# Shifted-window transformer block: layer norm, windowed attention and GELU MLP

A Trainium2 kernel in raw Bass, and a series of changes to it. Each change is traced through the code, then its result is given.

The kernel works on 64 units of 16 windows (784 tokens) and keeps the residual of every unit in `xres`. An attention phase runs a software pipeline over steps `t`, in which each engine handles stages of several neighbouring units; operands are split into f16 high and low parts, and score operands are regrouped by DMAs from the sync engine. An MLP phase then runs a second pipeline: hidden values go to banks 0 to 5, pass through Gelu, and the second product collects in `banks[6]`. Buffers alternate by the parity of the unit. Each engine follows its own queue, and counted semaphores order what crosses engines.

## The inputs

The reference program's inputs, by name, type and shape:

~~~text
x: float32 [16, 56, 56, 48]
L0_conv_norm1_g: float32 [48]
L0_conv_norm1_b: float32 [48]
L0_conv_qkv_w: float32 [48, 144]
L0_conv_qkv_b: float32 [144]
L0_conv_rpb_table: float32 [169, 6]
L0_conv_proj_w: float32 [48, 48]
L0_conv_proj_b: float32 [48]
L0_conv_norm2_g: float32 [48]
L0_conv_norm2_b: float32 [48]
L0_conv_fc1_w: float32 [48, 192]
L0_conv_fc1_b: float32 [192]
L0_conv_fc2_w: float32 [192, 48]
L0_conv_fc2_b: float32 [48]
~~~

## The kernel

This version passes the check below. Parts that the changes do not touch are left out, as marked.

~~~python
import numpy as np
import concourse.bass as bass
from concourse import mybir
from contextlib import ExitStack
B, H, W, C = 16, 56, 56, 48
WS, SS, NH = 7, 3, 6
N = WS * WS
HD = C // NH
HID = 4 * C
NWX = W // WS
EPS = 1e-5
UW = 16
UNITS = B * (H // WS) * NWX // UW
EDGE = UNITS - UNITS // (H // WS)
TOK = UW * N
CH = 7
PT = TOK // CH
HALF = TOK // 2
PAIRS = UW // 2
G, HP = 2, 3
GP = 64
AP_ = GP + N
FULL = 128
KQ = 32
KD = HP * HD
MROW = KQ + KD
HEADS = HP * G
LOW = HD * HEADS
ROWS = LOW + HD * HEADS
TROW = ROWS
HL = 2 * C + 1
COLS = HP * N
CP = HD + 1
SX, SWT = 4096.0, 64.0
SQ = 16.0
SB = SQ * SQ
SM = 4096.0
SV = 64.0
SO = 256.0
LOGP = 8 * float(np.log(2.0))
WQ = 0
WK = FULL
WV = 2 * FULL
WF1 = WV + C
WF1B = WF1 + FULL
WP = WF1B + 2 * FULL
WCOLS = WP + C
HTOK = 4 * PT
GW = HTOK + FULL - PT
TLAG = 3
PLAG = 5
def exists(u):
    return not isinstance(u, int) or 0 <= u < UNITS
def done(u):
    return min(max(u + 1, 0), UNITS) if isinstance(u, int) else u + 1
def wait(engine, semaphore, value):
    if not (isinstance(value, int) and value <= 0):
        engine.wait_ge(semaphore, value)
def t_pair(t, slot):
    return (t - 1, slot - TLAG) if slot >= TLAG else (t - 2, slot - TLAG + PAIRS)
def v_pair(t, slot):
    return (t - 1, slot - PLAG) if slot >= PLAG else (t - 2, slot - PLAG + PAIRS)
def blocks_of(u, par):
    return 8 * HP * (u - par) + 16 * HP
def lin_at(t, k):
    if not isinstance(t, int):
        return 6 * t + 1 + k
    return (4 * done(t) + (min(k, 4) if exists(t + 1) else 0) + done(t - 4) + (1 if k > 4 and exists(t - 3) else 0)
            + done(t - 1) + (1 if k > 5 and exists(t) else 0))
def swin_block_kernel(nc, x, weights, gains, shifts, w2, b2, rpb, headrow_d, grow_d, maskt, ident, onescol, out):
    f32, f16 = mybir.dt.float32, mybir.dt.float16
    ALU, ACT, AX = mybir.AluOpType, mybir.ActivationFunctionType, mybir.AxisListType
    ctx = ExitStack()
    with ctx:
        def sb(name, shape, dt, within=ctx):
            return within.enter_context(nc.sbuf_tensor(name, shape, dt))
        def sem(name):
            return ctx.enter_context(nc.semaphore(name))
        xres = sb("xres", [PT, UNITS, CH * C], f32)
        nmean = sb("nmean", [PT, CH], f32)
        xc = [sb(f"xc{i}", [PT, CH, C], f32) for i in range(2)]
        sq = sb("sq", [PT, CH, C], f32)
        ssum = sb("ssum", [PT, CH], f32)
        sqsum = sb("sqsum", [PT, CH], f32)
        var = sb("var", [PT, CH], f32)
        rstd = sb("rstd", [PT, CH], f32)
        mhalf = sb("mhalf", [PT, CH], f32)
        xn = sb("xn", [PT, CH, C], f32)
        xtok = sb("xtok", [PT, CH, FULL], f16)
        wh = sb("wh", [HL, WCOLS], f16)
        wl = sb("wl", [HL, WCOLS], f16)
        w2h = sb("w2h", [128, 3, C], f16)
        w2l = sb("w2l", [128, 3, C], f16)
        b2t = sb("b2t", [PT, C], f32)
        idt = sb("idt", [FULL, FULL], f16)
        banks = [ctx.enter_context(nc.psum_tensor(f"bank{i}", [128, 512], f32)) for i in range(7)]
        psT = ctx.enter_context(nc.psum_tensor("psT", [128, 1024], f16))
        lin, sc, st, po = banks[0], banks[1:3], banks[3:5], banks[5:7]
        s_x = [sem(f"x_loaded{i}") for i in range(2)]
        s_const = sem("constants_loaded")
        s_prep = sem("weights_prepared")
        s_prep_p = sem("shift_products")
        s_link = sem("preparation_chain")
        s_sum = sem("sums_ready")
# ... lines 105 to 111 left out
        s_xhi = sem("x_high_ready")
        s_xlo = sem("x_low_ready")
        s_xtp = sem("x_transposed")
        s_xT = sem("xT_ready")
        s_lin = sem("lin_full")
        s_linfree = sem("lin_free")
        s_high = sem("qk_high_ready")
        s_vhigh = sem("v_high_ready")
        s_sb = sem("score_operands_ready")
        s_tb = [sem(f"tscore_operands_ready{i}") for i in range(2)]
        s_qg = sem("q_blocks_ready")
        s_kg = sem("k_blocks_ready")
        s_vz = sem("v_blocks_cleared")
        s_s = sem("scores_full")
        s_max = sem("rowmax_ready")
        s_m16 = sem("m16_ready")
        s_mtp = sem("m_transposed")
        s_mT = sem("mT_ready")
        s_mrow = sem("m_rows_written")
# ... lines 131 to 135 left out
        s_norm = sem("attention_normalized")
        s_ohi = sem("o_high_ready")
        s_olo = sem("o_low_ready")
        s_otp = sem("o_transposed")
        s_OT = sem("OT_ready")
        s_pads = sem("mlp_pads_ready")
        s_h = sem("hidden_full")
        s_g = sem("gelu_ready")
        s_gl = sem("gelu_low_ready")
        s_x1b = sem("x1_with_bias")
        s_y = sem("y_full")
        s_yo = sem("y_ready")
        s_store = [sem(f"stored{i}") for i in range(2)]
        NCONST = 16 * 10
        def x_of(u):
            return xres[:, bass.ds(u, 1), :].rearrange("p u (c n) -> p (u c) n", n=C)
        def ln_sum(dve, u):
            nc.vector.tensor_reduce(ssum[:, :], x_of(u), AX.X, ALU.add).then_inc(s_sum, 1)
        def ln_mean(dve, n):
            dve.wait_ge(s_sum, n)
            nc.vector.tensor_scalar(nmean[:, :], ssum[:, :], -1.0 / C, None, ALU.mult).then_inc(s_mean, 1)
        def ln_centre(pool, u, par, n):
            wait(pool, s_xn, n - 2)
            pool.wait_ge(s_mean, n)
            nc.gpsimd.tensor_tensor(xc[par][:, :, :], x_of(u), nmean[:, :].unsqueeze(2).to_broadcast([PT, CH, C]),
                                    ALU.add).then_inc(s_xc, 1)
        def ln_square(act, par, n):
            wait(act, s_sqsum, n - 1)
            act.wait_ge(s_xc, n)
            nc.scalar.activation(sq[:, :, :], xc[par][:, :, :], ACT.Square).then_inc(s_sq, 1)
        def ln_sum_squares(dve, n):
            dve.wait_ge(s_sq, n)
            wait(dve, s_var, n - 1)
            nc.vector.tensor_reduce(sqsum[:, :], sq[:, :, :], AX.X, ALU.add).then_inc(s_sqsum, 1)
        def ln_variance(dve, n):
            dve.wait_ge(s_sqsum, n)
            nc.vector.tensor_scalar(var[:, :], sqsum[:, :], 1.0 / C, EPS, ALU.mult, ALU.add).then_inc(s_var, 1)
        def ln_rsqrt(pool, n):
            wait(pool, s_xn, n - 1)
            pool.wait_ge(s_var, n)
            nc.gpsimd.tensor_tensor(rstd[:, :], var[:, :], mhalf[:, :], ALU.pow).then_inc(s_pow, 1)
        def ln_scale(pool, par, n):
            wait(pool, s_xlo, n - 1)
            pool.wait_ge(s_pow, n + 1)
            nc.gpsimd.tensor_tensor(xn[:, :, :], xc[par][:, :, :], rstd[:, :].unsqueeze(2).to_broadcast([PT, CH, C]),
                                    ALU.mult).then_inc(s_xn, 1)
        def ln_high(act, n):
            act.wait_ge(s_xn, n)
            wait(act, s_xtp, n - 1)
            nc.scalar.activation(xtok[:, :, 0:C], xn[:, :, :], ACT.Copy, scale=SX).then_inc(s_xhi, 1)
        def ln_low(dve, n):
            dve.wait_ge(s_xhi, n)
            nc.vector.scalar_tensor_tensor(xtok[:, :, C:2 * C], xn[:, :, :], SX, xtok[:, :, 0:C],
                                           ALU.mult, ALU.subtract).then_inc(s_xlo, 1)
        def x_transposes(pe, n):
            pe.wait_ge(s_xlo, n)
            for c in range(CH):
                i = nc.tensor.transpose(psT[:, c * PT:(c + 1) * PT], xtok[:, c, :], idt[0:PT, 0:PT])
            i.then_inc(s_xtp, 1)
        actx = ExitStack()
        ctx.enter_context(actx)
        def sba(name, shape, dt):
            return sb(name, shape, dt, actx)
# ... lines 199 to 211 left out
        QAB = [sba(f"QAB{i}", [FULL, 2, UW, GP], f16) for i in range(2)]
        KA = [sba(f"KA{i}", [FULL, UW, GP], f16) for i in range(2)]
        KM = sba("KM", [FULL, UW, N], f16)
# ... lines 215 to 229 left out
        OT = sba("OT", [HL, TOK + FULL - PT], f16)
        def v_src(w, g):
            return lin[w * GP:w * GP + N, 0:PAIRS * C].rearrange("p (a g d) -> p a g d", g=G, d=HD)[:, :, g, :]
        def v_dst(V, par, w, g):
            return V[par][g * GP:g * GP + N, w, :, :, g * CP:g * CP + HD].rearrange("p a h d -> p (a h) d")
        def attention_phase(e, step, prepare):
            step(-2, 0, False)
            if prepare:
                prepare()
            for t in range(-1, 3):
                step(t, t % 2, False)
            with e.Fori(3, EDGE - 2, 2) as i:
                step(i, 1, False)
                step(i + 1, 0, False)
            for t in range(EDGE - 1, EDGE + 2):
                step(t, t % 2, False)
            with e.Fori(EDGE + 2, UNITS - 3, 2) as i:
                step(i, 0, True)
                step(i + 1, 1, True)
            for t in range(UNITS - 2, UNITS + 3):
                step(t, t % 2, True)
        def wrapped(u, late):
            return u >= EDGE if isinstance(u, int) else late
        block = actx.enter_context(nc.Block())
        @block.sync
        def _(sp):
            def load(u, par):
                wait(sp, s_x[par], 8 * (u - par))
                sp.dma_start(xres[:, bass.ds(u, 1), :], x[bass.ds(u, 1), :, :].rearrange("u p n -> p u n")).then_inc(s_x[par], 16)
            for u in range(2):
                load(u, u % 2)
            for dst, src in ((w32, weights), (gain, gains), (shift, shifts), (idt, ident),  (w2f, w2), (b2t, b2),
                             (rpb32[0:PT], rpb[0:PT]), (rpb32[PT:AP_], rpb[PT:AP_]),
                             (mask32[0:PT], maskt[0:PT]), (mask32[PT:AP_], maskt[PT:AP_])):
                sp.dma_start(dst[:] if dst in (w32, gain, shift, idt, w2f, b2t) else dst, src).then_inc(s_const, 16)
            load(2, 0)
            def step(t, par, late):
                new = 1 - par
                if exists(t + 5) and not late:
                    load(t + 5, 1 - par)
                if isinstance(t, int) and t == EDGE + 1:
                    load(t + 6, par)
                if exists(t - 1):
                    sp.wait_ge(s_mT, done(t - 1))
                    for g in range(G):
                        sp.dma_start(Qh[new][TROW + g:TROW + g + 1, 1, :, :, 0:N].rearrange("o a w n -> o (a w) n"),
                                     mT[:, g * GP:g * GP + N]).then_inc(s_mrow, 16)
                if exists(t + 1):
                    sp.wait_ge(s_linfree, lin_at(t, 1) + 1)
                    for hp in range(HP):
                        sp.dma_start(KAh[new][hp:ROWS:HP, hp, :, :], KA[new][hp:ROWS:HP, :, :]).then_inc(s_sb, 16)
                if exists(t):
                    wait(sp, s_st, PAIRS * done(t - 2))
                    if not exists(t + 1):
                        sp.wait_ge(s_linfree, lin_at(t - 1, 3) + 1)
                    for hp in range(HP):
                        sp.dma_start(Qh[par][hp:ROWS:HP, :, hp, :, :], QAB[par][hp:ROWS:HP, :, :, :]).then_inc(s_tb[par], 16)
            attention_phase(sp, step, None)
        @block.gpsimd
        def _(pool):
            nc.gpsimd.memset(mhalf[:, :], -0.5).then_inc(s_pow, 1)
            pool.wait_ge(s_pow, 1)
            def step(t, par, late):
                def low(u, p):
                    pool.wait_ge(s_exp, PAIRS * u + p + 1)
                    nc.gpsimd.tensor_tensor(pl[p % 4][:, :, :, 0:N].rearrange("p a w n -> p w a n"), p32[p % 4][:, :, :, :],
                                            ph[p % 4][:, :, :, 0:N].rearrange("p a w n -> p w a n"),
                                            ALU.subtract).then_inc(s_pl, 1)
                for s in range(PAIRS):
                    u, p = t_pair(t, s)
                    if exists(u):
                        low(u, p)
                    if exists(t + 2):
                        if s == 1:
                            ln_centre(pool, t + 2, par, t + 3)
                        if s == 3:
                            ln_rsqrt(pool, t + 3)
                        if s == 4:
                            ln_scale(pool, par, t + 3)
            def prepare():
                pool.wait_ge(s_prep, 1)
            attention_phase(pool, step, prepare)
        @block.scalar
        def _(act):
            def step(t, par, late):
                def qk_high(j):
                    new, piece = 1 - par, slice(8 * (j % 2), 8 * (j % 2) + 8)
                    src = lin[:, 0:HALF].rearrange("p (w n) -> p w n", n=N)
                    act.wait_ge(s_lin, lin_at(t, j) + 1)
                    if j < 2:
                        wait(act, s_linfree, lin_at(t - 1, j) + 1 if exists(t) else 0)
                        nc.scalar.activation(KM[:, piece, :], src, ACT.Copy, scale=lorow[:, 0:1]).then_inc(s_high, 1)
                    else:
                        if j == 2:
                            wait(act, s_qg, done(t))
                            if exists(t - 1):
                                act.wait_ge(s_tb[new], blocks_of(t - 1, new))
                            wait(act, s_sb, 16 * HP * done(t - 1))
                        nc.scalar.activation(QAB[new][:, 0, piece, 0:N], src, ACT.Copy,
                                             scale=SQ / (SX * SWT)).then_inc(s_high, 1)
                def v_high():
                    act.wait_ge(s_lin, lin_at(t, 5) + 1)
                    wait(act, s_pv, PAIRS * done(t - 2))
                    for w in range(2):
                        for g in range(G):
                            i = nc.scalar.activation(v_dst(Vh, par, w, g), v_src(w, g), ACT.Copy, scale=SV / (SX * SWT))
                    i.then_inc(s_vhigh, 1)
                def exp(u, p):
                    act.wait_ge(s_st, PAIRS * u + p + 1)
                    wait(act, s_pv, PAIRS * u + p - 3)
                    src = st[p % 2][0:AP_, 0:2 * COLS].rearrange("p (w a n) -> p w a n", w=2, n=N)
                    nc.scalar.activation(ph[p % 4][:, :, :, 0:N].rearrange("p a w n -> p w a n"), src, ACT.Exp,
                                         scale=1.0 / SB)
                    nc.scalar.activation(p32[p % 4][:, :, :, :], src, ACT.Exp, scale=1.0 / SB).then_inc(s_exp, 1)
                for s in range(PAIRS):
                    if exists(t + 1) and 1 <= s < 5:
                        qk_high(s - 1)
                    if exists(t + 2) and s == 6:
                        ln_high(act, t + 3)
                    if exists(t) and s == 6:
                        v_high()
                    u, p = t_pair(t, s)
                    if exists(u):
                        exp(u, p)
                    if exists(t - 3) and s == 1:
                        act.wait_ge(s_otp, done(t - 3))
                        nc.scalar.activation(OT[:, 0:TOK].rearrange("p (w n) -> p w n", n=N),
                                             psT[0:HL, :].rearrange("p (w n) -> p w n", n=GP)[:, :, 0:N],
                                             ACT.Copy).then_inc(s_OT, 1)
                    if exists(t + 2) and s == 2:
                        ln_square(act, par, t + 3)
                    if exists(t - 2) and s == 6:
                        act.wait_ge(s_norm, 2 * done(t - 2))
                        nc.scalar.activation(otok[:, :, 0:C], on[:, :, :], ACT.Copy).then_inc(s_ohi, 1)
                    if exists(t + 2) and s == 7:
                        act.wait_ge(s_xtp, done(t + 2))
                        nc.scalar.activation(xT[par][:, :, 0:N], psT[0:HL, 0:TOK].rearrange("p (w n) -> p w n", n=N),
                                             ACT.Copy).then_inc(s_xT, 1)
            def prepare():
                act.wait_ge(s_prep, 1)
            attention_phase(act, step, prepare)
        @block.tensor
        def _(pe):
            pe.wait_ge(s_const, NCONST)
            nc.tensor.matmul(banks[0][0:HL, 0:WF1], shift[:, 0, :], w32[0:C, 0:WF1], start=True, stop=True).then_inc(s_prep_p, 1)
            nc.tensor.matmul(banks[1][0:HL, 0:WP - WF1], shift[:, 1, :], w32[0:C, WF1:WP], start=True, stop=True)\
              .then_inc(s_prep_p, 1)
            def step(t, par, late):
                def lin_free(k):
                    wait(pe, s_linfree, lin_at(t, k))
                def qk_piece(j):
                    col = (WK, WQ)[j // 2]
                    if j == 0:
                        pe.wait_ge(s_xT, done(t + 1))
                    lin_free(j)
                    tok = xT[1 - par][:, 8 * (j % 2):8 * (j % 2) + 8, 0:N]
                    nc.tensor.matmul(lin[:, 0:HALF], wh[:, col:col + FULL], tok, start=True, stop=False)
                    nc.tensor.matmul(lin[:, 0:HALF], wl[:, col:col + FULL], tok, start=False, stop=True).then_inc(s_lin, 1)
                def v_piece():
                    lin_free(5)
                    for p in range(PAIRS):
                        tok = xT[par][:, 2 * p:2 * p + 2, :].rearrange("p w n -> p (w n)")
                        dst = lin[:, p * C:(p + 1) * C]
                        nc.tensor.matmul(dst, tok, wh[:, WV:WV + C], start=True, stop=False)
                        i = nc.tensor.matmul(dst, tok, wl[:, WV:WV + C], start=False, stop=True)
                    i.then_inc(s_lin, 1)
                def bias_pair(bank, table, in_last_strip, p, start):
                    kind = 2 * in_last_strip
                    if p % 4 == 3:
                        src = table[:, kind:kind + 2, :]
                    else:
                        src = table[:, kind:kind + 1, :].to_broadcast([AP_, 2, COLS])
                    nc.tensor.matmul(bank[:, 0:2 * COLS].rearrange("p (w n) -> p w n", w=2), idt[0:AP_, :], src,
                                     start=start, stop=False, skip_group_check=True)
                def scores(u, upar, p):
                    bank = sc[p % 2]
                    if p == 0:
                        pe.wait_ge(s_sb, 16 * HP * done(u))
                        pe.wait_ge(s_qg, done(u))
                    wait(pe, s_max, PAIRS * u + p - 1)
                    bias_pair(bank, bs_h, wrapped(u, late), p, True)
                    for w in range(2):
                        i = nc.tensor.matmul(bank[:, w * COLS:(w + 1) * COLS],
                                             QAg[upar][:, 2 * p + w, :, :].rearrange("p g n -> p (g n)"),
                                             KAh[upar][:, :, 2 * p + w, 0:N], start=False, stop=True, skip_group_check=True)
                    i.then_inc(s_s, 1)
                def t_scores(u, upar, p):
                    bank = st[p % 2]
                    if p == 0:
                        pe.wait_ge(s_tb[upar], blocks_of(u, upar))
                        pe.wait_ge(s_kg, done(u))
                        pe.wait_ge(s_mrow, 16 * G * done(u))
                    wait(pe, s_exp, PAIRS * u + p - 1)
                    bias_pair(bank, bt_h, wrapped(u, late), p, True)
                    bias_pair(bank, bt_l, wrapped(u, late), p, False)
                    for w in range(2):
                        for level in range(2):
                            i = nc.tensor.matmul(bank[:, w * COLS:(w + 1) * COLS],
                                                 KAg[upar][:, 2 * p + w, :, :].rearrange("p g n -> p (g n)"),
                                                 Qh[upar][:, level, :, 2 * p + w, 0:N], start=False, stop=True, skip_group_check=True)
                    i.then_inc(s_st, 1)
                def pv(u, upar, p):
                    pe.wait_ge(s_pl, PAIRS * u + p + 1)
                    if p == 0:
                        pe.wait_ge(s_linfree, lin_at(t, 0))
                    if p % 4 == 0:
                        wait(pe, s_norm, 2 * (u - 1) + p // 4 + 1)
                    for hp in range(HP):
                        at = (p % 4 * HP + hp) * 2 * G * CP
                        dst = po[p // 4][:, at:at + 2 * G * CP].rearrange("p (w n) -> p w n", w=2)
                        for k, (pr, v) in enumerate(((ph, Vh), (ph, Vl), (pl, Vh))):
                            i = nc.tensor.matmul(dst, pr[p % 4][:, hp, :, :].rearrange("p w n -> p (w n)"),
                                                 v[upar][:, :, p, hp, :], start=(k == 0), stop=(k == 2))
                    i.then_inc(s_pv, 1)
                for s in range(PAIRS):
                    u, p = t_pair(t, s)
                    if exists(u):
                        t_scores(u, 1 - par if s >= TLAG else par, p)
                    if s + 1 < PAIRS and exists(t):
                        scores(t, par, s + 1)
                    if s + 1 == PAIRS and exists(t + 1):
                        scores(t + 1, 1 - par, 0)
                    if exists(t - 1) and s == 0:
                        pe.wait_ge(s_m16, done(t - 1))
                        pe.wait_ge(s_xT, done(t + 1))
                        nc.tensor.transpose(psT[:, 0:AP_], m16[:, :], idt[0:AP_, 0:AP_]).then_inc(s_mtp, 1)
                    if exists(t - 3) and s == 1:
                        pe.wait_ge(s_olo, done(t - 3))
# ... lines 458 to 481 left out
            def prepare():
                pe.wait_ge(s_prep, 1)
            attention_phase(pe, step, prepare)
        @block.vector
        def _(dve):
            chain = [0]
            def link(i):
                chain[0] += 1
                i.then_inc(s_link, 1)
                dve.wait_ge(s_link, chain[0])
            for k in (*QAB, *QAg, *KAh, *KAg):
                nc.vector.memset(k[:, :, :, :], 0.0)
            for k in KA:
                nc.vector.memset(k[:, :, :], 0.0)
            for k in Qh:
                nc.vector.memset(k[:, :, :, :, :], 0.0)
            for k in (*Vh, *Vl):
# ... lines 499 to 501 left out
            for k in Vh:
                for g in range(G):
                    nc.vector.memset(k[g * GP:g * GP + N, :, :, :, g * CP + HD], SV / SO)
            for k in xT:
                nc.vector.memset(k[:, :, :], 0.0)
            nc.vector.memset(xtok[:, :, 2 * C:HL], SX)
            nc.vector.memset(xtok[:, :, HL:FULL], 0.0)
            nc.vector.memset(otok[:, :, 2 * C:HL], SO)
# ... lines 510 to 514 left out
            nc.vector.memset(m16[:, :], 0.0)
            flat = "p w n -> p (w n)"
            def step(t, par, late):
                new = 1 - par
                def k_low(j):
                    piece = slice(8 * j, 8 * j + 8)
                    dve.wait_ge(s_high, 4 * done(t) + j + 1)
                    if j == 0:
                        wait(dve, s_kg, done(t - 1))
                        if exists(t - 1):
                            dve.wait_ge(s_tb[new], blocks_of(t - 1, new))
                        wait(dve, s_sb, 16 * HP * done(t - 1))
                    nc.vector.scalar_tensor_tensor(KA[new][:, piece, 0:N], lin[:, 0:HALF].rearrange("p (w n) -> p w n", n=N),
                                                   SQ / (SX * SWT), KM[:, piece, :], ALU.mult,
                                                   ALU.subtract).then_inc(s_linfree, 1)
                def q_low(j):
                    piece = slice(8 * j, 8 * j + 8)
                    dve.wait_ge(s_high, 4 * done(t) + j + 3)
                    nc.vector.scalar_tensor_tensor(QAB[new][:, 1, piece, 0:N],
                                                   lin[:, 0:HALF].rearrange("p (w n) -> p w n", n=N),
                                                   SQ / (SX * SWT), QAB[new][:, 0, piece, 0:N],
                                                   ALU.mult, ALU.subtract).then_inc(s_linfree, 1)
                def v_low():
                    dve.wait_ge(s_vhigh, done(t))
                    for w in range(2):
                        for g in range(G):
                            i = nc.vector.scalar_tensor_tensor(v_dst(Vl, par, w, g), v_src(w, g), SV / (SX * SWT),
                                                               v_dst(Vh, par, w, g), ALU.mult, ALU.subtract)
                    i.then_inc(s_linfree, 1)
                def block(dst, src, g):
                    return nc.vector.tensor_scalar(dst[:, :, g, 0:N + 1], src[:, :, 0:N + 1], grow[:, g:g + 1], None, ALU.mult)
                def rmax(p):
                    dve.wait_ge(s_s, PAIRS * t + p + 1)
                    if p == 0:
                        wait(dve, s_m16, done(t - 1))
                    nc.vector.tensor_reduce(rowmax[:, 2 * p:2 * p + 2, :],
                                            sc[p % 2][0:AP_, 0:2 * COLS].rearrange("p (a n) -> p a n", n=N),
                                            AX.X, ALU.max).then_inc(s_max, 1)
                def invert_sums(b):
                    dve.wait_ge(s_pv, PAIRS * (t - 2) + 4 * b + 4)
                    sums = po[b][0:AP_, 0:4 * HP * 2 * G * CP].rearrange("p (a d) -> p a d", d=CP)[:, :, HD]
                    nc.vector.reciprocal(rsum[:, b, :], sums).then_inc(s_rsum, 1)
                def normalize(b):
                    dve.wait_ge(s_rsum, 2 * (t - 2) + b + 1)
                    for w in range(2):
                        r = slice(w * GP, w * GP + N)
                        o = po[b][r, 0:4 * HP * 2 * G * CP].rearrange("p (a w g d) -> p a w g d", w=2, g=G, d=CP)[:, :, w, :, :]
                        dst = on[r, 4 * b:4 * b + 4, :].rearrange("p a (h g d) -> p (a h) g d", g=G, d=HD)
                        rs = rsum[r, b, :].rearrange("p (a w g) -> p a w g", w=2, g=G)[:, :, w, :]
                        i = nc.vector.tensor_tensor(dst, o[:, :, :, 0:HD], rs.unsqueeze(3).to_broadcast([N, 4 * HP, G, HD]),
                                                    ALU.mult)
                    i.then_inc(s_norm, 1)
                for s in range(PAIRS):
# ... lines 568 to 597 left out
                    if exists(t - 3) and s == 5:
                        dve.wait_ge(s_lin, lin_at(t, 4) + 1)
                        y = lin[0:PT, 0:CH * C].rearrange("p (c n) -> p c n", n=C)
                        nc.vector.scalar_tensor_tensor(x_of(t - 3), y, 1.0 / (SO * SWT), x_of(t - 3),
                                                       ALU.mult, ALU.add).then_inc(s_linfree, 1)
                    if exists(t) and s == 5:
                        wait(dve, s_st, PAIRS * done(t - 2))
# ... lines 605 to 614 left out
                    if exists(t) and s == 7:
                        dve.wait_ge(s_max, PAIRS * done(t))
                        nc.vector.tensor_scalar(m16[:, 0:HP * UW].rearrange("p (a w) -> p a w", a=HP),
                                                rowmax[:, :, :].rearrange("p w a -> p a w"), -1.0 / SM, LOGP * SB / SM,
                                                ALU.mult, ALU.add).then_inc(s_m16, 1)
                    if exists(t - 2) and s == 7:
                        dve.wait_ge(s_ohi, done(t - 2))
                        nc.vector.tensor_tensor(otok[:, :, C:2 * C], on[:, :, :], otok[:, :, 0:C],
                                                ALU.subtract).then_inc(s_olo, 1)
            def prepare():
                dve.wait_ge(s_const, NCONST)
# ... lines 626 to 668 left out
        gl = [sb(f"gl{i}", [128, 3, GW], f16) for i in range(2)]
        ybuf = [sb(f"ybuf{i}", [PT, CH * C], f32) for i in range(2)]
        def mlp_phase(e, step):
            for t in range(-5, 3):
                step(t, t % 2)
            with e.Fori(3, UNITS - 8, 2) as i:
                step(i, 1)
                step(i + 1, 0)
            for t in range(UNITS - 7, UNITS + 1):
                step(t, t % 2)
        block = ctx.enter_context(nc.Block())
        @block.sync
        def _(sp):
            def step(t, par):
                if exists(t - 1):
                    sp.wait_ge(s_yo, done(t - 1))
                    sp.dma_start(out[bass.ds(t - 1, 1), :, :].rearrange("u p n -> p (u n)"),
                                 ybuf[1 - par][:, :]).then_inc(s_store[1 - par], 16)
            mlp_phase(sp, step)
            for par in range(2):
                sp.wait_ge(s_store[par], 16 * UNITS // 2)
        @block.gpsimd
        def _(pool):
            def step(t, par):
                n = t + 5 + UNITS
                if exists(t + 4):
                    ln_centre(pool, t + 4, par, n)
                if exists(t + 3):
                    ln_rsqrt(pool, n - 1)
                    ln_scale(pool, 1 - par, n - 1)
                if exists(t + 4):
                    nc.gpsimd.tensor_tensor(x_of(t + 4), x_of(t + 4), b2t[:, :].unsqueeze(1).to_broadcast([PT, CH, C]),
                                            ALU.add).then_inc(s_x1b, 1)
            mlp_phase(pool, step)
        @block.scalar
        def _(act):
            def step(t, par):
                def gelu(k):
                    act.wait_ge(s_h, 3 * t + k + 1)
                    wait(act, s_gl, 3 * (t - 1) + k + 1)
                    hb = banks[3 * par + k]
                    cols = HTOK if k == 0 else 3 * PT
                    if k == 0:
                        wait(act, s_y, t - 1)
                    for dst in (gh[par], gel):
                        i = nc.scalar.activation(dst[:, k, 0:cols], hb[:, 0:cols], ACT.Gelu, scale=1.0 / (SX * SWT))
                        if k == 2:
                            i = nc.scalar.activation(dst[0:64, k, cols:HTOK], hb[0:64, cols:HTOK], ACT.Gelu,
                                                     scale=1.0 / (SX * SWT))
                    i.then_inc(s_g, 1)
                n = t + 5 + UNITS
                if isinstance(t, int) and t == 0:
                    act.wait_ge(s_pads, 1)
                if exists(t + 2):
                    ln_high(act, n - 2)
                if exists(t):
                    gelu(0)
                if exists(t + 1):
                    act.wait_ge(s_xtp, n - 3)
                    nc.scalar.activation(hT[1 - par][:, :], psT[0:HL, 0:TOK], ACT.Copy).then_inc(s_xT, 1)
                if exists(t):
                    gelu(1)
                if exists(t + 4):
                    ln_square(act, par, n)
                if exists(t):
                    gelu(2)
            mlp_phase(act, step)
        @block.tensor
        def _(pe):
            def step(t, par):
                if exists(t):
                    pe.wait_ge(s_xT, t + 1 + UNITS)
                    wait(pe, s_g, 3 * (t - 1))
                    for k in range(2):
                        lo, hi = (0, HTOK) if k == 0 else (HTOK, TOK)
                        dst = banks[3 * par + k][:, 0:hi - lo]
                        nc.tensor.matmul(dst, wh[:, WF1:WF1 + FULL], hT[par][:, lo:hi], start=True, stop=False)
                        nc.tensor.matmul(dst, wl[:, WF1:WF1 + FULL], hT[par][:, lo:hi], start=False, stop=True).then_inc(s_h, 1)
                    for k in range(2):
                        lo, hi = (0, HTOK) if k == 0 else (HTOK, TOK)
                        col = WF1B + k * FULL
                        for m, wt in enumerate((wh, wl)):
                            i = nc.tensor.matmul(banks[3 * par + 2][:, 0:hi - lo], wt[:, col:col + FULL], hT[par][:, lo:hi],
                                                 start=(k == 0 and m == 0), stop=(k == 1 and m == 1), skip_group_check=True)
                    i.then_inc(s_h, 1)
                if exists(t - 1):
                    pe.wait_ge(s_gl, 3 * t)
                    wait(pe, s_yo, t - 1)
                    for c in range(CH):
                        k, at = c // 4, (c % 4) * PT
                        dst = banks[6][:, c * C:(c + 1) * C]
                        terms = [(a[1 - par], r, wt, j) for r, j in ((k, 0), (2, 1 + k))
                                 for a, wt in ((gh, w2h), (gh, w2l), (gl, w2h))]
                        for m, (a, r, wt, j) in enumerate(terms):
                            i = nc.tensor.matmul(dst, a[:, r, at:at + FULL], wt[:, j, :], start=(m == 0), stop=(m == 5))
                    i.then_inc(s_y, 1)
                if exists(t + 2):
                    pe.wait_ge(s_xT, t + 2 + UNITS)
                    x_transposes(pe, t + 3 + UNITS)
            mlp_phase(pe, step)
        @block.vector
        def _(dve):
            nc.vector.memset(gel[64:128, 2, 3 * PT:HTOK], 0.0)
            for k in (*gh, *gl):
                i = nc.vector.memset(k[:, :, :], 0.0)
            i.then_inc(s_pads, 1)
            def step(t, par):
                def split(k):
                    dve.wait_ge(s_g, 3 * t + k + 1)
                    cols = 3 * PT if k == 1 else HTOK
                    nc.vector.tensor_tensor(gl[par][:, k, 0:cols], gel[:, k, 0:cols], gh[par][:, k, 0:cols],
                                            ALU.subtract).then_inc(s_gl, 1)
                n = t + 5 + UNITS
                if exists(t):
                    split(0)
                if exists(t + 2):
                    ln_low(dve, n - 2)
                if exists(t):
                    split(1)
                if exists(t + 5):
                    dve.wait_ge(s_xc, n)
                    ln_sum(dve, t + 5)
                    ln_mean(dve, n + 1)
                if exists(t):
                    split(2)
                if exists(t + 4):
                    ln_sum_squares(dve, n)
                    dve.wait_ge(s_pow, n)
                    ln_variance(dve, n)
                if exists(t - 1):
                    dve.wait_ge(s_y, done(t - 1))
                    dve.wait_ge(s_x1b, done(t - 1))
                    wait(dve, s_store[1 - par], 8 * (t - 1 - (1 - par)))
                    nc.vector.scalar_tensor_tensor(ybuf[1 - par][:, :].rearrange("p (c n) -> p c n", n=C),
                                                   banks[6][0:PT, 0:CH * C].rearrange("p (c n) -> p c n", n=C),
                                                   1.0 / SWT, x_of(t - 1), ALU.mult, ALU.add).then_inc(s_yo, 1)
            mlp_phase(dve, step)
def _windows(x):
    x = np.roll(x, (-SS, -SS), axis=(1, 2)).reshape(B, H // WS, WS, NWX, WS, C)
    x = x.transpose(1, 0, 3, 2, 4, 5).reshape(UNITS, CH, PT, C)
    return np.ascontiguousarray(x.transpose(0, 2, 1, 3)).reshape(UNITS, PT, CH * C)
def _image(y):
    y = y.reshape(UNITS, PT, CH, C).transpose(0, 2, 1, 3).reshape(H // WS, B, NWX, WS, WS, C)
    y = y.transpose(1, 0, 3, 2, 4, 5).reshape(B, H, W, C)
    return np.ascontiguousarray(np.roll(y, (SS, SS), axis=(1, 2)))
def _weights(qkv_w, qkv_b, proj_w, proj_b, fc1_w, fc1_b):
    def stack(w, b):
        return np.concatenate([w, w, b[None]], axis=0)
    qkv = stack(qkv_w, qkv_b)
    w = np.zeros((HL, WCOLS), np.float32)
    for k, at in enumerate((WQ, WK)):
        cols = qkv[:, k * C:(k + 1) * C].reshape(HL, HP, G, HD)
        for quadrant in range(4):
            c = at + quadrant * KQ
            w[:, c:c + KD] = cols[:, :, quadrant % 2, :].reshape(HL, KD)
    w[2 * C, WK + MROW:WK + MROW + G] = SM / SQ
    w[:, WV:WV + C] = qkv[:, 2 * C:3 * C]
# ... lines 826 to 831 left out
def _position_bias(table):
    i = np.arange(N)
    r, c = i // WS, i % WS
    at = (r[:, None] - r[None, :] + WS - 1) * (2 * WS - 1) + (c[:, None] - c[None, :] + WS - 1)
    out = np.zeros((AP_, 2, HP, N), np.float32)
    for g in range(G):
        for hp in range(HP):
            m = table[:, 2 * hp + g][at]
            out[g * GP:g * GP + N, 0, hp] = m
            out[g * GP:g * GP + N, 1, hp] = m.T
    return out.reshape(AP_, 2, COLS)
def _window_mask():
    out = np.zeros((AP_, 4, HP, N), np.float32)
    i = np.arange(N)
    for kind in range(4):
        row = (i // WS >= WS - SS) if kind // 2 else np.zeros(N, bool)
        col = (i % WS >= WS - SS) if kind % 2 else np.zeros(N, bool)
        region = 2 * row + col
        m = np.where(region[:, None] != region[None, :], -100.0, 0.0)
        for g in range(G):
            out[g * GP:g * GP + N, kind] = m[:, None, :]
    return out.reshape(AP_, 4, COLS)
def kernel(**inputs):
# ... lines 855 to 891 left out
    args = [nc.dram_tensor(f"in_{k}", a.shape, mybir.dt.from_np(a.dtype), kind="ExternalInput").ap()
            for k, a in arrays.items()]
    out = nc.dram_tensor("out_y", (UNITS, PT, CH * C), mybir.dt.float32, kind="ExternalOutput").ap()
# ... lines 895 to 898 left out
~~~

## The check

Each version is built for the chip and then run in the instruction-level simulator with its race detector on. The run must end, and the outputs must be finite and agree with the reference within bounds. A version can fail by a data race (a PSUM bank conflict among them), a semaphore race, a deadlock, NaN or inf, wrong values, a read of memory that it has not written, or a refusal by the build. The simulator fills memory that was never written with NaN and refuses most reads of bytes that still belong to an earlier tile.

## Change 1, to the kernel above

~~~diff
--- before.py
+++ after.py
@@ -25,7 +25,7 @@
 KD = HP * HD
 MROW = KQ + KD
 HEADS = HP * G
-LOW = HD * HEADS
+LOW = 66
 ROWS = LOW + HD * HEADS
 TROW = ROWS
 HL = 2 * C + 1
@@ -60,8 +60,6 @@
     return (t - 1, slot - TLAG) if slot >= TLAG else (t - 2, slot - TLAG + PAIRS)
 def v_pair(t, slot):
     return (t - 1, slot - PLAG) if slot >= PLAG else (t - 2, slot - PLAG + PAIRS)
-def blocks_of(u, par):
-    return 8 * HP * (u - par) + 16 * HP
 def lin_at(t, k):
     if not isinstance(t, int):
         return 6 * t + 1 + k
@@ -118,7 +116,7 @@
         s_high = sem("qk_high_ready")
         s_vhigh = sem("v_high_ready")
         s_sb = sem("score_operands_ready")
-        s_tb = [sem(f"tscore_operands_ready{i}") for i in range(2)]
+        s_tb = sem("tscore_operands_ready")
         s_qg = sem("q_blocks_ready")
         s_kg = sem("k_blocks_ready")
         s_vz = sem("v_blocks_cleared")
@@ -283,7 +281,7 @@
                     if not exists(t + 1):
                         sp.wait_ge(s_linfree, lin_at(t - 1, 3) + 1)
                     for hp in range(HP):
-                        sp.dma_start(Qh[par][hp:ROWS:HP, :, hp, :, :], QAB[par][hp:ROWS:HP, :, :, :]).then_inc(s_tb[par], 16)
+                        sp.dma_start(Qh[par][hp:ROWS:HP, :, hp, :, :], QAB[par][hp:ROWS:HP, :, :, :]).then_inc(s_tb, 16)
             attention_phase(sp, step, None)
         @block.gpsimd
         def _(pool):
@@ -322,8 +320,7 @@
                     else:
                         if j == 2:
                             wait(act, s_qg, done(t))
-                            if exists(t - 1):
-                                act.wait_ge(s_tb[new], blocks_of(t - 1, new))
+                            wait(act, s_tb, 16 * HP * done(t - 1))
                             wait(act, s_sb, 16 * HP * done(t - 1))
                         nc.scalar.activation(QAB[new][:, 0, piece, 0:N], src, ACT.Copy,
                                              scale=SQ / (SX * SWT)).then_inc(s_high, 1)
@@ -416,7 +413,7 @@
                 def t_scores(u, upar, p):
                     bank = st[p % 2]
                     if p == 0:
-                        pe.wait_ge(s_tb[upar], blocks_of(u, upar))
+                        pe.wait_ge(s_tb, 16 * HP * done(u))
                         pe.wait_ge(s_kg, done(u))
                         pe.wait_ge(s_mrow, 16 * G * done(u))
                     wait(pe, s_exp, PAIRS * u + p - 1)
@@ -521,8 +518,7 @@
                     dve.wait_ge(s_high, 4 * done(t) + j + 1)
                     if j == 0:
                         wait(dve, s_kg, done(t - 1))
-                        if exists(t - 1):
-                            dve.wait_ge(s_tb[new], blocks_of(t - 1, new))
+                        wait(dve, s_tb, 16 * HP * done(t - 1))
                         wait(dve, s_sb, 16 * HP * done(t - 1))
                     nc.vector.scalar_tensor_tensor(KA[new][:, piece, 0:N], lin[:, 0:HALF].rearrange("p (w n) -> p w n", n=N),
                                                    SQ / (SX * SWT), KM[:, piece, :], ALU.mult,
~~~

The change sets `LOW` to 66, which moves `ROWS` and `TROW` to 114, and replaces the two parity semaphores `s_tb` with one semaphore counted over all units. Two things are to be checked: whether a wait on `s_tb` for `16 * HP * done(u)` is met only after unit `u`'s own copies into `Qh` have landed, and whether rows selected through `ROWS` and `TROW` match the operands' row layout.

Each unit adds three copies of 16 to `s_tb`, so unit 62 takes it from 2976 to 3024 and unit 63 goes on from there. In step 63, slot 3, PE waits for `16 * HP * done(u)` = 3024 and then reads `Qh[0]`. For t below 63 the copies stand behind `sp.wait_ge(s_linfree, lin_at(t, 1) + 1)`, raised by `k_low` after its own wait on `s_tb` for unit t - 1.

In step 63 `if exists(t + 1):` is false. SP waits for `s_st` at 8 * 62 = 496, which unit 61 meets, and for `s_linfree` at `lin_at(62, 3) + 1` = 377, behind a wait on `s_tb` for only 2976. `s_mT` follows `scores`, which does not read `Qh`. Six copies can then be in flight on one semaphore. The Trainium skill's DMA page says a later DMA's early completions can fill such a count, so PE can pass with unit 62's rows missing.

At the second place, `hp:114:3` names 38 rows on both sides of each copy, and `TROW + 1` = 115 lies inside 128 partitions.

Verdict: it fails with a semaphore race.

Result: the version failed with a semaphore race.

~~~text
SemaphoreRace: SP (I-285) increments semaphore 123:tscore_operands_ready from 3024 to 3040 and is not ordered after PE (I-4489)'s wait for it >= 3024, which can be met by SP (I-277) (incremented it to 2992), SP (I-278) (incremented it to 3008), SP (I-279) (incremented it to 3024) and also by SP (I-278) (incremented it to 3008), SP (I-279) (incremented it to 3024) and this update: on hardware the wait may pass after either.
~~~

## Change 2, to the kernel above

~~~diff
--- before.py
+++ after.py
@@ -92,6 +92,8 @@
         w2h = sb("w2h", [128, 3, C], f16)
         w2l = sb("w2l", [128, 3, C], f16)
         b2t = sb("b2t", [PT, C], f32)
+        b2r = sb("b2r", [1, 2, CH, C], f16)
+        ones = sb("ones", [1, FULL], f16)
         idt = sb("idt", [FULL, FULL], f16)
         banks = [ctx.enter_context(nc.psum_tensor(f"bank{i}", [128, 512], f32)) for i in range(7)]
         psT = ctx.enter_context(nc.psum_tensor("psT", [128, 1024], f16))
@@ -696,9 +698,6 @@
                 if exists(t + 3):
                     ln_rsqrt(pool, n - 1)
                     ln_scale(pool, 1 - par, n - 1)
-                if exists(t + 4):
-                    nc.gpsimd.tensor_tensor(x_of(t + 4), x_of(t + 4), b2t[:, :].unsqueeze(1).to_broadcast([PT, CH, C]),
-                                            ALU.add).then_inc(s_x1b, 1)
             mlp_phase(pool, step)
         @block.scalar
         def _(act):
@@ -707,18 +706,15 @@
                     act.wait_ge(s_h, 3 * t + k + 1)
                     wait(act, s_gl, 3 * (t - 1) + k + 1)
                     hb = banks[3 * par + k]
-                    cols = HTOK if k == 0 else 3 * PT
+                    cols = 3 * PT if k == 1 else HTOK
                     if k == 0:
                         wait(act, s_y, t - 1)
                     for dst in (gh[par], gel):
                         i = nc.scalar.activation(dst[:, k, 0:cols], hb[:, 0:cols], ACT.Gelu, scale=1.0 / (SX * SWT))
-                        if k == 2:
-                            i = nc.scalar.activation(dst[0:64, k, cols:HTOK], hb[0:64, cols:HTOK], ACT.Gelu,
-                                                     scale=1.0 / (SX * SWT))
                     i.then_inc(s_g, 1)
                 n = t + 5 + UNITS
                 if isinstance(t, int) and t == 0:
-                    act.wait_ge(s_pads, 1)
+                    act.wait_ge(s_pads, 2)
                 if exists(t + 2):
                     ln_high(act, n - 2)
                 if exists(t):
@@ -754,13 +750,19 @@
                 if exists(t - 1):
                     pe.wait_ge(s_gl, 3 * t)
                     wait(pe, s_yo, t - 1)
+                    y = banks[6][:, 0:CH * C]
+                    nc.tensor.matmul(y, ones[:, :], b2r[:, 0, :, :].rearrange("o c n -> o (c n)"), start=True, stop=False,
+                                     skip_group_check=True)
+                    nc.tensor.matmul(y, ones[:, :], b2r[:, 1, :, :].rearrange("o c n -> o (c n)"), start=False, stop=False,
+                                     skip_group_check=True)
                     for c in range(CH):
                         k, at = c // 4, (c % 4) * PT
                         dst = banks[6][:, c * C:(c + 1) * C]
                         terms = [(a[1 - par], r, wt, j) for r, j in ((k, 0), (2, 1 + k))
                                  for a, wt in ((gh, w2h), (gh, w2l), (gl, w2h))]
                         for m, (a, r, wt, j) in enumerate(terms):
-                            i = nc.tensor.matmul(dst, a[:, r, at:at + FULL], wt[:, j, :], start=(m == 0), stop=(m == 5))
+                            i = nc.tensor.matmul(dst, a[:, r, at:at + FULL], wt[:, j, :], start=False, stop=(m == 5),
+                                                 skip_group_check=True)
                     i.then_inc(s_y, 1)
                 if exists(t + 2):
                     pe.wait_ge(s_xT, t + 2 + UNITS)
@@ -768,7 +770,11 @@
             mlp_phase(pe, step)
         @block.vector
         def _(dve):
-            nc.vector.memset(gel[64:128, 2, 3 * PT:HTOK], 0.0)
+            nc.vector.memset(ones[:, :], 1.0)
+            b2 = b2t[0:1, :].unsqueeze(1).to_broadcast([1, CH, C])
+            nc.vector.tensor_scalar(b2r[:, 0, :, :], b2, SWT, None, ALU.mult).then_inc(s_pads, 1)
+            dve.wait_ge(s_pads, 1)
+            nc.vector.scalar_tensor_tensor(b2r[:, 1, :, :], b2, SWT, b2r[:, 0, :, :], ALU.mult, ALU.subtract)
             for k in (*gh, *gl):
                 i = nc.vector.memset(k[:, :, :], 0.0)
             i.then_inc(s_pads, 1)
@@ -797,7 +803,6 @@
                     ln_variance(dve, n)
                 if exists(t - 1):
                     dve.wait_ge(s_y, done(t - 1))
-                    dve.wait_ge(s_x1b, done(t - 1))
                     wait(dve, s_store[1 - par], 8 * (t - 1 - (1 - par)))
                     nc.vector.scalar_tensor_tensor(ybuf[1 - par][:, :].rearrange("p (c n) -> p c n", n=C),
                                                    banks[6][0:PT, 0:CH * C].rearrange("p (c n) -> p c n", n=C),
~~~

The change adds the second MLP bias through two matmuls into `banks[6]` instead of a GpSimd addition, and lets `gelu(2)` cover `HTOK` columns on all partitions. Two things are to be checked: whether every later product in `banks[6]` accumulates onto the bias exactly once, and whether rows 64 to 127 of `banks[3 * par + 2]` in columns `3 * PT:HTOK` contribute nothing to the output.

`ones` is [1, 128] and each half of `b2r` has 336 columns, so the `start=True` matmul clears the bank's bits on all four quadrants and writes columns 0:336. The second bias matmul and the 7 * 6 products have `start=False`, and 7 * 48 = 336: each finds its bits set and adds. The halves of `b2r` sum to 64 times the bias, `1.0 / SWT` makes that one, and the GpSimd addition is gone. `gelu` reads banks 0 to 5, and `wait(pe, s_yo, t - 1)` holds the next start behind the last read.

The k = 0 product spans `FULL` weight columns and `HTOK` tokens, so rows 64 to 127 of columns 336:448 are written and finite. Chunk 3 multiplies them by slot 1 of `w2h` and `w2l`. The kernel above is right for chunk 3 with zeros in those rows, and right for chunks 0 to 2, where the same rows of slot 1 meet values of tokens 448 onward. Those rows of slot 1 therefore carry no weight, and finite values add nothing.

Verdict: it passes the check.

Result: the version passed the check.

## Change 3, on top of change 2

~~~diff
--- before.py
+++ after.py
@@ -144,7 +144,6 @@
         s_h = sem("hidden_full")
         s_g = sem("gelu_ready")
         s_gl = sem("gelu_low_ready")
-        s_x1b = sem("x1_with_bias")
         s_y = sem("y_full")
         s_yo = sem("y_ready")
         s_store = [sem(f"stored{i}") for i in range(2)]
@@ -706,7 +705,7 @@
                     act.wait_ge(s_h, 3 * t + k + 1)
                     wait(act, s_gl, 3 * (t - 1) + k + 1)
                     hb = banks[3 * par + k]
-                    cols = 3 * PT if k == 1 else HTOK
+                    cols = HTOK if k == 0 else 3 * PT
                     if k == 0:
                         wait(act, s_y, t - 1)
                     for dst in (gh[par], gel):
~~~

The change removes the semaphore `s_x1b` and makes `gelu` cover `HTOK` columns only for `k == 0`, with `3 * PT` columns for the other two. Two things are to be checked: whether `gel[:, 2, 3 * PT:HTOK]` is written before `split(2)` reads it, and whether `gh[:, 2, 3 * PT:HTOK]` holds the hidden values that the second MLP product needs.

In the version it starts from, the MLP phase's Vector prelude writes `ones`, `b2r`, `gh` and `gl`; `gel` is filled by `gelu` alone. With `cols = HTOK if k == 0 else 3 * PT`, `gelu(2)` writes columns 0:336 of `gel[:, 2]`. `split(2)` keeps `cols = 3 * PT if k == 1 else HTOK`, so it reads 448. In step 0 its wait for `s_g` at 3 is met by the three `gelu` calls, and it then reads 112 columns, 336:448, that nothing in the phase has written. On a chip the leftovers there would pass through `gl` into `banks[6]`.

`gh` was cleared by the prelude, and `gelu(2)` leaves its columns 336:448 at zero. Chunk c = 3 has `at` = 336 and multiplies these by slot 1 of `w2h`, so tokens 336 to 447 lose a third of their hidden values. That is a second fault, but it shows only when finished outputs are compared, while `split(2)` of unit 0 reads the unwritten columns before any product of the MLP phase enters `banks[6]`.

Verdict: it reads memory that it has not written, or goes out of bounds.

Result: the version read memory that it had not written, or went out of bounds.

~~~text
RuntimeError: Attempt to read data for sbuf tensor gel (id: 78) accessed memory that's potentially conflicting with
  - mask32 (line 76, 
~~~

## Change 4, on top of change 2

~~~diff
--- before.py
+++ after.py
@@ -144,7 +144,6 @@
         s_h = sem("hidden_full")
         s_g = sem("gelu_ready")
         s_gl = sem("gelu_low_ready")
-        s_x1b = sem("x1_with_bias")
         s_y = sem("y_full")
         s_yo = sem("y_ready")
         s_store = [sem(f"stored{i}") for i in range(2)]
@@ -714,7 +713,7 @@
                     i.then_inc(s_g, 1)
                 n = t + 5 + UNITS
                 if isinstance(t, int) and t == 0:
-                    act.wait_ge(s_pads, 2)
+                    act.wait_ge(s_pads, 1)
                 if exists(t + 2):
                     ln_high(act, n - 2)
                 if exists(t):
~~~

The change removes the semaphore `s_x1b` and lowers the Scalar engine's wait on `s_pads` at `t == 0` from 2 to 1. Two things are to be checked: whether the memsets of `gh` are ordered before the first `gelu` writes there, and whether `ones` and both halves of `b2r` are complete before the bias matmuls read them.

`s_pads` is raised once by the first `b2r` write and once by the last of the four memsets, so a wait for 1 lets the Scalar engine go on while `gh` is still being cleared. `gelu(0)` in step 0 also waits for `s_h`. PE raises that after `s_xT` reaches 65, the copy into `hT` that follows `s_xtp` at 65, whose transposes wait for `s_xlo` at 65. That increment comes from `ln_low` in Vector step -2, queued behind the whole prelude. The Trainium skill's PSUM page calls VectorE's queue strict FIFO, so the memsets precede every `gelu` write.

The bias matmuls first run in PE step 1, after `pe.wait_ge(s_gl, 3 * t)` at 3. The third increment belongs to `split(2)` of unit 0, again a Vector instruction behind `ones` and both writes of `b2r`. The second of these reads the first half only after `dve.wait_ge(s_pads, 1)`. `s_x1b` had neither an increment nor a wait in the version it starts from, so its removal touches no order.

Verdict: it passes the check.

Result: the version passed the check.
